# Fused adaLN attention plus GRU kernel: semaphore layout, work split across queues, schedule of the next batch's projection, and the output-projection weight

A Trainium2 kernel in raw Bass, reviewed for correctness before it was run.

## The reference

~~~python
import numpy as np
import jax
import jax.numpy as jnp
def _softmax(x, axis=-1):
    return jax.nn.softmax(x, axis=axis)
def _gelu(x):
    return jax.nn.gelu(x, approximate=True)
def _silu(x):
    return jax.nn.silu(x)
def _sigmoid(x):
    return jax.nn.sigmoid(x)
def _layernorm(x, axis=-1, eps=1e-05):
    m = jnp.mean(x, axis=axis, keepdims=True)
    v = jnp.var(x, axis=axis, keepdims=True)
    return (x - m) / jnp.sqrt(v + eps)
def _scatter_add(tgt, idx, src, axis=0):
    return tgt.at[idx].add(src)
def _segment_sum(src, seg, n):
    return jax.ops.segment_sum(src, seg, n)
kernel_name = 'mk_cond_resid_d2_seqx_r4_64bf8c'
def setup_inputs(seed: int=0):
    np.random.seed(seed)
    _w = jnp.asarray
    def _rec_inputs():
        import jax
        import jax.numpy as jnp
        _rk = jax.random.key(seed)
        x = -0.0003929 + 0.9999 * jax.random.normal(jax.random.fold_in(_rk, 1), (16, 256, 512), jnp.float32)
        _lenS = 256 - jax.random.randint(jax.random.fold_in(_rk, 7), (16,), 0, max(1, 256 // 4) + 1, jnp.int32)
        _lenS2 = 256 - jax.random.randint(jax.random.fold_in(_rk, 8), (16,), 0, max(1, 256 // 4) + 1, jnp.int32)
        cond_2048 = 0.00782532 + 1.00527 * jax.random.normal(jax.random.fold_in(_rk, 11), (16, 512), jnp.float32)
        return (x, cond_2048)
    x, cond_2048 = _rec_inputs()
    def _L0_cond_setup():
        import jax, jax.numpy as jnp
        import numpy as np
        HEADS = 16
        EPS = 1e-06
        def _rms_norm(x, g):
            xf = x.astype(jnp.float32)
            y = xf * jax.lax.rsqrt(jnp.mean(xf * xf, axis=-1, keepdims=True) + EPS)
            return y.astype(x.dtype) * g
        key = jax.random.key(seed)
        ks = jax.random.split(key, 6)
        b, n, dim, emb_dim = (4, 512, 512, 512)
        d_head = dim // HEADS
        return {'x': jax.random.normal(ks[0], (b, n, dim), jnp.float32), 'emb': jax.random.normal(ks[1], (b, 1, emb_dim), jnp.float32), 'W_emb': jax.random.normal(ks[2], (emb_dim, 2 * dim), jnp.float32) * emb_dim ** (-0.5), 'b_emb': jnp.zeros((2 * dim,), jnp.float32), 'g_norm': jnp.ones((dim,), jnp.float32), 'W_qkv': jax.random.normal(ks[3], (dim, 3 * dim), jnp.float32) * dim ** (-0.5), 'g_q': jnp.ones((d_head,), jnp.float32), 'g_k': jnp.ones((d_head,), jnp.float32), 'W_out': jax.random.normal(ks[4], (dim, dim), jnp.float32) * dim ** (-0.5)}
    _L0_cond_all = _L0_cond_setup()
    _L0_cond_in = {k: v for k, v in _L0_cond_all.items() if k in ('W_emb', 'b_emb', 'g_norm', 'W_qkv', 'g_q', 'g_k', 'W_out')}
    del _L0_cond_all
    def _L1_cond_setup():
        import jax, jax.numpy as jnp
        import numpy as np
        B, T, D = (16, 128, 512)
        key = jax.random.key(seed)
        k0, k1, k2, k3 = jax.random.split(key, 4)
        scale = 1.0 / np.sqrt(D)
        return {'initial_state': jax.random.normal(k0, (B, D), jnp.float32), 'inputs': jax.random.normal(k1, (B, T, D), jnp.float32), 'W_ih': jax.random.normal(k2, (D, 3 * D), jnp.float32) * scale, 'W_hh': jax.random.normal(k3, (D, 3 * D), jnp.float32) * scale, 'b_ih': jnp.zeros((3 * D,), jnp.float32), 'b_hh': jnp.zeros((3 * D,), jnp.float32)}
    _L1_cond_all = _L1_cond_setup()
    _L1_cond_in = {k: v for k, v in _L1_cond_all.items() if k in ('W_ih', 'W_hh', 'b_ih', 'b_hh')}
    del _L1_cond_all
    return {'x': x, 'cond_2048': cond_2048, 'L0_cond_W_emb': _L0_cond_in['W_emb'], 'L0_cond_b_emb': _L0_cond_in['b_emb'], 'L0_cond_g_norm': _L0_cond_in['g_norm'], 'L0_cond_W_qkv': _L0_cond_in['W_qkv'], 'L0_cond_g_q': _L0_cond_in['g_q'], 'L0_cond_g_k': _L0_cond_in['g_k'], 'L0_cond_W_out': _L0_cond_in['W_out'], 'L1_cond_W_ih': _L1_cond_in['W_ih'], 'L1_cond_W_hh': _L1_cond_in['W_hh'], 'L1_cond_b_ih': _L1_cond_in['b_ih'], 'L1_cond_b_hh': _L1_cond_in['b_hh']}
def reference(x, cond_2048, L0_cond_W_emb, L0_cond_b_emb, L0_cond_g_norm, L0_cond_W_qkv, L0_cond_g_q, L0_cond_g_k, L0_cond_W_out, L1_cond_W_ih, L1_cond_W_hh, L1_cond_b_ih, L1_cond_b_hh):
    import jax
    import jax.numpy as jnp
    def _L0_cond_ref(x, emb, W_emb, b_emb, g_norm, W_qkv, g_q, g_k, W_out):
        import jax, jax.numpy as jnp
        import numpy as np
        HEADS = 16
        EPS = 1e-06
        def _rms_norm(x, g):
            xf = x.astype(jnp.float32)
            y = xf * jax.lax.rsqrt(jnp.mean(xf * xf, axis=-1, keepdims=True) + EPS)
            return y.astype(x.dtype) * g
        b, n, dim = x.shape
        h = HEADS
        d = dim // h
        scale_shift = emb @ W_emb + b_emb
        scale, shift = jnp.split(scale_shift, 2, axis=-1)
        xn = _rms_norm(x, g_norm) * (1.0 + scale) + shift
        qkv = xn @ W_qkv
        qkv = qkv.reshape(b, n, 3, h, d)
        q, k, v = jnp.moveaxis(qkv, 2, 0)
        q = jnp.swapaxes(q, 1, 2)
        k = jnp.swapaxes(k, 1, 2)
        v = jnp.swapaxes(v, 1, 2)
        q = _rms_norm(q, g_q)
        k = _rms_norm(k, g_k)
        logits = jnp.einsum('bhqd,bhkd->bhqk', q, k) * d ** (-0.5)
        attn = jax.nn.softmax(logits, axis=-1)
        o = jnp.einsum('bhqk,bhkd->bhqd', attn, v)
        o = jnp.swapaxes(o, 1, 2).reshape(b, n, dim)
        return o + o @ W_out
    def _L1_cond_ref(initial_state, inputs, W_ih, W_hh, b_ih, b_hh):
        import jax, jax.numpy as jnp
        import numpy as np
        B, T, D = (16, 128, 512)
        def cell(h, x):
            gi = x @ W_ih + b_ih
            gh = h @ W_hh + b_hh
            i_r, i_z, i_n = jnp.split(gi, 3, axis=-1)
            h_r, h_z, h_n = jnp.split(gh, 3, axis=-1)
            r = jax.nn.sigmoid(i_r + h_r)
            z = jax.nn.sigmoid(i_z + h_z)
            n = jnp.tanh(i_n + r * h_n)
            h_new = (1.0 - z) * n + z * h
            return (h_new, h_new)
        xs = jnp.swapaxes(inputs, 0, 1)
        _, hs = jax.lax.scan(cell, initial_state, xs)
        return jnp.swapaxes(hs, 0, 1)
    x = x + _L0_cond_ref(x, cond_2048[:, None, :], L0_cond_W_emb, L0_cond_b_emb, L0_cond_g_norm, L0_cond_W_qkv, L0_cond_g_q, L0_cond_g_k, L0_cond_W_out)
    x = x + _L1_cond_ref(cond_2048, x, L1_cond_W_ih, L1_cond_W_hh, L1_cond_b_ih, L1_cond_b_hh)
    return x
_drawn_inputs = setup_inputs
def setup_inputs(seed=0):
    import zlib
    import numpy as np
    out = dict(_drawn_inputs(seed))
    spreads = {'L0_cond_b_emb': (0.0, 0.1),
     'L0_cond_g_norm': (1.0, 0.2),
     'L0_cond_g_q': (1.0, 0.6),
     'L0_cond_g_k': (1.0, 0.6),
     'L1_cond_b_ih': (0.0, 0.311),
     'L1_cond_b_hh': (0.0, 0.499)}
    factors = {}
    for name, (base, spread) in spreads.items():
        noise = np.random.default_rng([zlib.crc32(name.encode()), seed]).standard_normal(out[name].shape)
        drawn = base * np.exp(spread * noise) if base else spread * noise
        out[name] = jnp.asarray(drawn.astype(out[name].dtype))
    for name, factor in factors.items():
        out[name] = (out[name] * factor).astype(out[name].dtype)
    return out
~~~

## The kernel before

This version failed with a semaphore race:

~~~text
SemaphoreRace: PE (I-1753) waits for semaphore $100 s_lc >= 16, which can be met by SP (I-52) (incremented it to 16) and also by SP (I-63) (incremented it to 176): on hardware the wait may pass after either.
~~~

~~~python
from contextlib import ExitStack
import concourse.bass as bass
from concourse import mybir
F32 = mybir.dt.float32
ALU = mybir.AluOpType
ACT = mybir.ActivationFunctionType
AXX = mybir.AxisListType.X
NB = 16
T = 256
D = 512
NH = 16
DH = 32
KC = 4
ST = 8
NT = T // ST
EPS = 1e-6
class Sem:
    def __init__(self, handle):
        self.h = handle
        self.n = 0
    def up(self, k):
        self.n += k
        return (self, self.n)
class Queues:
    def __init__(self):
        self.q = {}
    def put(self, engine, fn, waits, sem, k):
        tok = sem.up(k) if sem is not None else None
        self.q.setdefault(engine, []).append((list(waits), fn, sem, k))
        return tok
    def emit(self, engine, eng):
        reached = {}
        for waits, fn, sem, k in self.q.get(engine, []):
            for tok in waits:
                if tok is None:
                    continue
                s, v = tok
                if reached.get(id(s), 0) < v:
                    eng.wait_ge(s.h, v)
                    reached[id(s)] = v
            ins = fn(eng)
            if sem is not None:
                ins.then_inc(sem.h, k)
def cond_resid_kernel(nc, x, cond, W_emb, b_emb, g_norm, W_qkv, g_q, g_k, W_out, W_ih, W_hh, b_ih, b_hh, out):
    scr = nc.dram_tensor("scr", [NT, 128, 4 * D], F32, kind="Internal").ap()
    with ExitStack() as ctx:
        def sb(name, shape):
            return ctx.enter_context(nc.sbuf_tensor(name, shape, F32))
        def sem(name):
            return Sem(ctx.enter_context(nc.semaphore(name)))
        Q = Queues()
        def pe(fn, *waits, inc=None):
            return Q.put("pe", fn, waits, inc, 1)
        def dve(fn, *waits, inc=None):
            return Q.put("dve", fn, waits, inc, 1)
        def act(fn, *waits, inc=None):
            return Q.put("act", fn, waits, inc, 1)
        before = [None]
        def pool(fn, *waits, inc):
            before[0] = Q.put("pool", fn, [before[0], *waits], inc, 1)
            return before[0]
        def dma(dst, src, *waits, inc):
            return Q.put("sp", lambda e: e.dma_start(dst, src), waits, inc, 16)
        oT = sb("oT", [128, KC, T, NB])
        wA = sb("wA", [128, KC, 3 * D])
        wout = sb("wout", [128, KC, D])
        wih = sb("wih", [128, KC, 3 * D])
        ident = sb("ident", [128, 128])
        Aff = sb("Aff", [128, KC, NB])
        Shf = sb("Shf", [128, KC, NB])
        condT = sb("condT", [128, KC, NB])
        cnat = oT[0:NB, 0, 0:32, :].rearrange("p t b -> p (t b)")
        vnat = oT[0:14, 0, 32:40, :].rearrange("p t b -> p (t b)")
        vT = sb("vT", [128, 14])
        bembc = vT[:, 0:8]
        gnc = vT[:, 8:12]
        gqk = vT[:, 12:14]
        gqs = sb("gqs", [128, 1])
        ssx = sb("ssx", [128, 2])
        msx = sb("msx", [128, 2])
        rx = sb("rx", [128, 2])
        ssq = sb("ssq", [128, 2, NH])
        msq = sb("msq", [128, 2, NH])
        rq = sb("rq", [128, 2, NH])
        mh = sb("mh", [128, NH])
        nmx = sb("nmx", [128, 2, 4])
        rsum = sb("rsum", [128, 2, 4])
        rinv = sb("rinv", [128, 2, 4])
        R = sb("R", [128, 20992])
        top = [0]
        def region(n):
            a = top[0]
            top[0] += n
            assert top[0] <= 20992
            return R[:, a:a + n]
        xb = region(1024).rearrange("p (i d) -> p i d", i=2)
        xnT = region(1024).rearrange("p (c t) -> p c t", c=KC)
        V = region(2048).rearrange("p (e i d) -> p e i d", e=2, i=2)
        raw = region(2048).rearrange("p (r d) -> p r d", r=4)
        sq = region(1024).rearrange("p (r d) -> p r d", r=2)
        qT = region(2048).rearrange("p (e c t) -> p e c t", e=2, c=KC)
        kT = region(512).rearrange("p (c t) -> p c t", c=KC)
        kbd = region(8192).rearrange("p (e c j t) -> p e c j t", e=2, c=KC, j=4)
        P = region(2048).rearrange("p (e j t) -> p e j t", e=2, j=4)
        PT = region(1024).rearrange("p (j k t) -> p j k t", j=4, k=2)
        rB = sb("rB", [128, 2, 128])
        rTs = sb("rTs", [128, 2, 128])
        wemb = kbd.rearrange("p e c j t -> p (e c j t)")[:, 0:KC * 2 * D].rearrange("p (c n) -> p c n", c=KC)
        top[0] = 0
        GI = region(8192).rearrange("p (e s g f) -> p e s g f", e=2, s=ST, g=4)
        outG = region(2048).rearrange("p (e s f) -> p e s f", e=2, s=ST)
        nat = region(4096).rearrange("p (e n) -> p e n", e=2)
        xnat = region(1024).rearrange("p (e n) -> p e n", e=2)
        x1T = region(1024).rearrange("p (e c t) -> p e c t", e=2, c=KC)
        bias = region(1536)
        bhh = outG.rearrange("p e s f -> p (e s f)")[:, 0:3 * D]
        hG = region(256).rearrange("p (e f) -> p e f", e=2)
        hT = region(128)
        bhn = region(128)
        tmp = region(128 * 9).rearrange("p (k f) -> p k f", k=9)
        v_ar, v_r, v_u, v_v, v_w, v_n, v_az, v_z, v_d = (tmp[:, k, :] for k in range(9))
        ps = ctx.enter_context(nc.psum_tensor("ps", [128, 8, 512], F32))
        pS = [ps[:, 2 * e:2 * e + 2, :].rearrange("p a (j t) -> p (a j) t", t=T) for e in range(2)]
        pP = ps[:, 4:6, :].rearrange("p a (j k t) -> p (a j) k t", j=2, k=2)
        pO = [ps[:, 6, 128 * e:128 * e + 128] for e in range(2)]
        pR = [ps[:, 6, 256 + 128 * e:384 + 128 * e] for e in range(2)]
        pM = ps[:, 7, :]
        s_lc = sem("s_lc")
        s_lwe = sem("s_lwe")
        s_lw = sem("s_lw")
        s_lwo = sem("s_lwo")
        s_lwh = sem("s_lwh")
        s_x = sem("s_x")
        s_id = sem("s_id")
        s_k0 = sem("s_k0")
        s_cT = sem("s_cT")
        s_cTs = sem("s_cTs")
        s_ss = sem("s_ss")
        s_aff = sem("s_aff")
        s_ssx = sem("s_ssx")
        s_rx = sem("s_rx")
        s_xs = sem("s_xs")
        s_xT = sem("s_xT")
        s_xn = sem("s_xn")
        s_qkv = sem("s_qkv")
        s_raw = sem("s_raw")
        s_sq = sem("s_sq")
        s_red = sem("s_red")
        s_rq = sem("s_rq")
        s_nrm = sem("s_nrm")
        s_qT = sem("s_qT")
        s_qTs = sem("s_qTs")
        s_kTs = sem("s_kTs")
        s_kbd = sem("s_kbd")
        s_v = sem("s_v")
        s_S = sem("s_S")
        s_mx = sem("s_mx")
        s_ex = sem("s_ex")
        s_ri = sem("s_ri")
        s_rb = sem("s_rb")
        s_P = sem("s_P")
        s_pa = sem("s_pa")
        s_pd = sem("s_pd")
        s_rT = sem("s_rT")
        s_pv = sem("s_pv")
        s_o = sem("s_o")
        t_c = dma(cnat, cond, inc=s_lc)
        t_we = dma(wemb, W_emb.rearrange("(c p) n -> p c n", p=128), inc=s_lwe)
        dma(vnat[0:8, :], b_emb.rearrange("(c p) -> c p", p=128), inc=s_lc)
        dma(vnat[8:12, :], g_norm.rearrange("(c p) -> c p", p=128), inc=s_lc)
        for j in range(4):
            dma(vnat[12:13, 32 * j:32 * j + 32], g_q.rearrange("(o p) -> o p", o=1), inc=s_lc)
            t_cs = dma(vnat[13:14, 32 * j:32 * j + 32], g_k.rearrange("(o p) -> o p", o=1), inc=s_lc)
        t_id0 = pool(lambda e: e.memset(ident[:, :], 0.0), inc=s_id)
        t_id = pool(lambda e: e.affine_select(out=ident[:, :], in_=ident[:, :], compare_op=ALU.not_equal, fill=1.0,
                                              base=0, pattern=[[-1, 128]], channel_multiplier=1), t_id0, inc=s_id)
        t_mh = pool(lambda e: e.memset(mh[:, :], -0.5), inc=s_id)
        xtok = {}
        def x_load(b):
            xtok["x"] = dma(xb, x[b].rearrange("(i p) d -> p i d", p=128), xtok.get("xT"), inc=s_x)
        def x_scale(b):
            for i in range(2):
                r = sqn[0] % 2
                sqn[0] += 1
                xtok["ssx"] = act(lambda e, i=i, r=r: e.activation(sq[:, r, :], xb[:, i, :], ACT.Square,
                                                                   accum_out=ssx[:, i:i + 1]),
                                  xtok["x"], sqfree.get(r), xtok.get("rx"), inc=s_ssx)
                sqfree[r] = xtok["ssx"]
            t = pool(lambda e: e.tensor_scalar(msx[:, :], ssx[:, :], 1.0 / D, EPS, ALU.mult, ALU.add),
                     xtok["ssx"], xtok.get("rx"), inc=s_rx)
            xtok["rx"] = pool(lambda e: e.tensor_tensor(rx[:, :], msx[:, :], mh[:, 0:2], ALU.pow),
                              t, t_mh, xtok.get("xs"), inc=s_rx)
            for i in range(2):
                xtok["xs"] = dve(lambda e, i=i: e.tensor_scalar(xb[:, i, :], xb[:, i, :], rx[:, i:i + 1], None, ALU.mult),
                                 xtok["rx"], inc=s_xs)
        misc = {"free": []}
        def x_transpose(b, half):
            v = pM.rearrange("p (c t) -> p c t", c=2)
            waits = [xtok["xs"], t_id, *misc["free"]]
            for k in range(2):
                for i in range(2):
                    c = 2 * half + k
                    last = k == 1 and i == 1
                    tok = pe(lambda e, k=k, i=i, c=c: e.transpose(v[:, k, 128 * i:128 * i + 128],
                                                                  xb[:, i, 128 * c:128 * c + 128], ident[:, :]),
                             *waits, inc=s_xT if last else None)
            if half:
                xtok["xT"] = tok
            for k in range(2):
                c = 2 * half + k
                xtok["xn"] = dve(lambda e, k=k, c=c: e.tensor_scalar(xnT[:, c, :], v[:, k, :], Aff[:, c, b:b + 1],
                                                                     Shf[:, c, b:b + 1], ALU.mult, ALU.add),
                                 tok, t_aff, xtok.get("qkv"), inc=s_xn)
            misc["free"] = [xtok["xn"]]
        sqn = [0]
        sqfree = {}
        rawn = [0]
        rawfree = {}
        redfree = {}
        gtok = {}
        ready = {}
        kready = {}
        used = {}
        def project(b, i, g):
            waits = [xtok["xn"], t_w, *misc["free"]]
            for c in range(KC):
                tok = pe(lambda e, c=c: e.matmul(pM[:, :], xnT[:, c, 128 * i:128 * i + 128],
                                                 wA[:, c, g * D:(g + 1) * D], start=(c == 0), stop=(c == KC - 1)),
                         *waits, inc=s_qkv if c == KC - 1 else None)
            xtok["qkv"] = tok
            if g == 2:
                t = act(lambda e: e.copy(V[:, b % 2, i, :], pM[:, :]), tok, used.get(("pv", b - 2)), inc=s_v)
                ready.setdefault(b, []).append(t)
                misc["free"] = [t]
                return
            r = rawn[0] % 4
            rawn[0] += 1
            t1 = act(lambda e: e.copy(raw[:, r, :], pM[:, :]), tok, rawfree.get(r), inc=s_raw)
            z = sqn[0] % 2
            sqn[0] += 1
            t2 = act(lambda e: e.activation(sq[:, z, :], pM[:, :], ACT.Square), tok, sqfree.get(z), inc=s_sq)
            misc["free"] = [t1, t2]
            z2 = r % 2
            t3 = dve(lambda e: e.tensor_reduce(ssq[:, z2, :], sq[:, z, :].rearrange("p (h d) -> p h d", d=DH), AXX,
                                               ALU.add), t2, redfree.get(z2), inc=s_red)
            sqfree[z] = t3
            t4 = pool(lambda e: e.tensor_scalar(msq[:, z2, :], ssq[:, z2, :], 1.0 / DH, EPS, ALU.mult, ALU.add),
                      t3, redfree.get(z2), inc=s_rq)
            t5 = pool(lambda e: e.tensor_tensor(rq[:, z2, :], msq[:, z2, :], mh[:, :], ALU.pow), t4, t_mh,
                      redfree.get(("n", z2)), inc=s_rq)
            redfree[z2] = t5
            rv = raw[:, r, :].rearrange("p (h d) -> p h d", d=DH)
            t6 = dve(lambda e: e.tensor_tensor(rv, rv, rq[:, z2, :].unsqueeze(2).to_broadcast([128, NH, DH]), ALU.mult),
                     t1, t5, inc=s_nrm)
            redfree[("n", z2)] = t6
            gtok[(b, i, g)] = (r, t6)
        def turn(b, i, g):
            r, t6 = gtok.pop((b, i, g))
            v = pM.rearrange("p (c t) -> p c t", c=KC)
            waits = [t6, t_id, *misc["free"]]
            for c in range(KC):
                tok = pe(lambda e, c=c: e.transpose(v[:, c, :], raw[:, r, 128 * c:128 * c + 128], ident[:, :]),
                         *waits, inc=s_qT if c == KC - 1 else None)
            rawfree[r] = tok
            if g == 0:
                t = dve(lambda e: e.tensor_scalar(qT[:, b % 2, :, 128 * i:128 * i + 128], v, gqs[:, 0:1], None, ALU.mult),
                        tok, t_gq, used.get(("S", b - 2)), inc=s_qTs)
                ready.setdefault(b, []).append(t)
                misc["free"] = [t]
                return
            t = act(lambda e: e.copy(kT, v), tok, kready.get("kbd"), inc=s_kTs)
            misc["free"] = [t]
            for j in range(4):
                t2 = pool(lambda e, j=j: e.tensor_copy(kbd[32 * j:32 * j + 32, b % 2, :, j, 128 * i:128 * i + 128],
                                                       kT[32 * j:32 * j + 32, :, :]),
                          t, t_kz, used.get(("S", b - 2)), inc=s_kbd)
            kready["kbd"] = t2
            ready.setdefault(b, []).append(t2)
        NU = NB * 8
        at = {}
        def unit(U):
            return U // 8, (U % 8) // 2, U % 2
        def a_scores(U):
            b, c, i = unit(U)
            e2 = U % 2
            for h in range(2):
                tok = pe(lambda e, h=h: e.matmul(ps[:, 2 * e2 + h, :], qT[:, b % 2, c, 128 * i:128 * i + 128],
                                                 kbd[:, b % 2, c, 2 * h:2 * h + 2, :].rearrange("p j t -> p (j t)"),
                                                 start=True, stop=True),
                         *ready[b], at.get(("ex", U - 2)), inc=s_S if h else None)
            at[("S", U)] = tok
            if U % 8 == 7:
                used[("S", b)] = tok
            at[("mx", U)] = dve(lambda e: e.tensor_reduce(nmx[:, e2, :], pS[e2], AXX, ALU.max, negate=True),
                                tok, at.get(("ex", U - 2)), inc=s_mx)
        def a_exp(U):
            e2 = U % 2
            for j in range(4):
                tok = act(lambda e, j=j: e.activation(P[:, e2, j, :], pS[e2][:, j, :], ACT.Exp, bias=nmx[:, e2, j:j + 1],
                                                      accum_out=rsum[:, e2, j:j + 1]),
                          at[("mx", U)], at.get(("T", U - 2)), at.get(("ri", U - 2)), inc=s_ex if j == 3 else None)
            at[("ex", U)] = tok
            at[("ri", U)] = dve(lambda e: e.reciprocal(rinv[:, e2, :], rsum[:, e2, :]), tok, at.get(("rb", U - 2)), inc=s_ri)
            at[("rb", U)] = pool(lambda e: e.tensor_copy(rB[:, e2, :].rearrange("p (j d) -> p j d", j=4),
                                                         rinv[:, e2, :].unsqueeze(2).to_broadcast([128, 4, DH])),
                                 at[("ri", U)], at.get(("rT", U - 2)), inc=s_rb)
        def a_turn(U):
            e2 = U % 2
            for j in range(4):
                for k in range(2):
                    tok = pe(lambda e, j=j, k=k: e.transpose(pP[:, j, k, :], P[:, e2, j, 128 * k:128 * k + 128], ident[:, :]),
                             at[("ex", U)], at.get(("pa", U - 1)), at.get(("pd", U - 1)),
                             inc=s_P if (j, k) == (3, 1) else None)
            at[("T", U)] = tok
            at[("rT", U)] = pe(lambda e: e.transpose(pR[e2], rB[:, e2, :], ident[:, :]), at[("rb", U)], at.get(("rc", U - 1)), at.get(("o", U - 1)), inc=s_rT)
            at[("pa", U)] = act(lambda e: e.copy(PT[:, 0:2, :, :], pP[:, 0:2, :, :]), at[("T", U)], at.get(("pv", U - 1)),
                                inc=s_pa)
            at[("pd", U)] = dve(lambda e: e.tensor_copy(PT[:, 2:4, :, :], pP[:, 2:4, :, :]), at[("T", U)],
                                at.get(("pv", U - 1)), inc=s_pd)
            at[("rc", U)] = act(lambda e: e.copy(rTs[:, e2, :], pR[e2]), at[("rT", U)], at.get(("o", U - 2)), inc=s_pa)
        def a_out(U):
            b, c, i = unit(U)
            e2 = U % 2
            for k in range(2):
                for j in range(4):
                    h = 4 * c + j
                    tok = pe(lambda e, j=j, k=k, h=h: e.matmul(pO[e2][32 * j:32 * j + 32, :],
                                                               V[:, b % 2, k, 32 * h:32 * h + 32], PT[:, j, k, :],
                                                               start=(k == 0), stop=(k == 1)),
                             at[("rc", U)], at[("pd", U)], at.get(("o", U - 1)),
                             inc=s_pv if (j, k) == (3, 1) else None)
            at[("pv", U)] = tok
            if U % 8 == 7:
                used[("pv", b)] = tok
            at[("o", U)] = dve(lambda e: e.tensor_tensor(oT[:, c, 128 * i:128 * i + 128, b], pO[e2], rTs[:, e2, :], ALU.mult),
                               tok, at[("rc", U)], inc=s_o)
        x_load(0)
        t_w = dma(wA[:, :, :], W_qkv.rearrange("(c p) n -> p c n", p=128), inc=s_lw)
        for c in range(KC):
            t_cT = pe(lambda e, c=c: e.transpose(pM[:, NB * c:NB * c + NB], cnat[:, 128 * c:128 * c + 128],
                                                 ident[0:NB, 0:NB]),
                      t_c, t_cs, t_id, inc=s_cT if c == KC - 1 else None)
        t_vT = pe(lambda e: e.transpose(pM[:, 128:142], vnat, ident[0:14, 0:14]), t_cs, inc=s_cT)
        t_vTs = dve(lambda e: e.tensor_copy(vT[:, :], pM[:, 128:142]), t_vT, inc=s_cTs)
        t_cTs = dve(lambda e: e.tensor_copy(condT[:, :, :], pM[:, 0:KC * NB].rearrange("p (c b) -> p c b", c=KC)),
                    t_cT, inc=s_cTs)
        pss = ps[:, 6, 0:2 * KC * NB].rearrange("p (m b) -> p m b", b=NB)
        for m in range(2 * KC):
            for c in range(KC):
                t_ss = pe(lambda e, m=m, c=c: e.matmul(pss[:, m, :], wemb[:, c, 128 * m:128 * m + 128], condT[:, c, :],
                                                       start=(c == 0), stop=(c == KC - 1)),
                          t_cTs, t_we, inc=s_ss if (m, c) == (2 * KC - 1, KC - 1) else None)
        t_a = dve(lambda e: e.tensor_tensor(Aff[:, :, :], pss[:, 0:KC, :],
                                            vT[:, 0:KC].unsqueeze(2).to_broadcast([128, KC, NB]), ALU.add),
                  t_ss, t_vTs, inc=s_aff)
        dve(lambda e: e.tensor_tensor(Shf[:, :, :], pss[:, KC:2 * KC, :],
                                      vT[:, KC:2 * KC].unsqueeze(2).to_broadcast([128, KC, NB]), ALU.add), inc=s_aff)
        t_gq0 = dve(lambda e: e.tensor_scalar(gqs[:, :], vT[:, 12:13], float(DH) ** -0.5, None, ALU.mult), inc=s_aff)
        t_gq = dve(lambda e: e.tensor_tensor(gqs[:, :], gqs[:, :], vT[:, 13:14], ALU.mult), t_gq0, inc=s_aff)
        t_aff = dve(lambda e: e.scalar_tensor_tensor(out=Aff[:, :, :], in0=Aff[:, :, :], scalar=1.0,
                                                     in1=gnc.unsqueeze(2).to_broadcast([128, KC, NB]),
                                                     op0=ALU.add, op1=ALU.mult), t_a, inc=s_aff)
        t_kz = pool(lambda e: e.memset(kbd, 0.0), t_ss, inc=s_k0)
        misc["free"] = [t_cTs]
        x_scale(0)
        x_transpose(0, 0)
        x_transpose(0, 1)
        x_load(1)
        t_wo = dma(wout[:, :, :], W_out.rearrange("(c p) n -> p c n", p=128), inc=s_lwo)
        t_wi = dma(wih[:, :, :], W_ih.rearrange("(c p) n -> p c n", p=128), inc=s_lwo)
        for i in range(2):
            project(0, i, 1)
            project(0, i, 0)
        project(0, 0, 2)
        turn(0, 0, 1)
        turn(0, 0, 0)
        project(0, 1, 2)
        x_scale(1)
        x_transpose(1, 0)
        x_transpose(1, 1)
        turn(0, 1, 1)
        turn(0, 1, 0)
        def slots(b):
            n, m = b + 1, b + 2
            s = {}
            if n < NB:
                s = {0: [lambda: project(n, 0, 1)], 2: [lambda: project(n, 0, 0)], 4: [lambda: project(n, 1, 1)],
                     5: [lambda: turn(n, 0, 1)], 6: [lambda: project(n, 1, 0)], 7: [lambda: turn(n, 0, 0)],
                     8: [lambda: project(n, 0, 2)], 10: [lambda: project(n, 1, 2)], 11: [lambda: turn(n, 1, 1)],
                     13: [lambda: turn(n, 1, 0)]}
            if m < NB:
                s.setdefault(0, []).insert(0, lambda: x_load(m))
                s.setdefault(6, []).append(lambda: x_scale(m))
                s.setdefault(12, []).append(lambda: x_transpose(m, 0))
                s.setdefault(14, []).append(lambda: x_transpose(m, 1))
            return s
        a_scores(0)
        a_exp(0)
        for U in range(NU):
            b = U // 8
            s = slots(b)
            u = U % 8
            if U + 1 < NU:
                a_scores(U + 1)
            if U:
                a_out(U - 1)
            for f in s.get(2 * u, []):
                f()
            a_turn(U)
            if U + 1 < NU:
                a_exp(U + 1)
            for f in s.get(2 * u + 1, []):
                f()
        a_out(NU - 1)
        t_A = [at[("o", NU - 1)], at[("ex", NU - 1)], at[("pv", NU - 1)], at[("pa", NU - 1)], at[("rc", NU - 1)],
               kready["kbd"], used[("S", NB - 1)]]
        s_bl = sem("s_bl")
        s_bz = sem("s_bz")
        s_b0 = sem("s_b0")
        s_xl = sem("s_xl")
        s_op = sem("s_op")
        s_x1 = sem("s_x1")
        s_1T = sem("s_1T")
        s_1c = sem("s_1c")
        s_g = sem("s_g")
        s_gb = sem("s_gb")
        s_st = sem("s_st")
        s_gl = sem("s_gl")
        s_rn = sem("s_rn")
        s_z = sem("s_z")
        s_ar = sem("s_ar")
        s_tr = sem("s_tr")
        s_u = sem("s_u")
        s_w = sem("s_w")
        s_n = sem("s_n")
        s_d = sem("s_d")
        s_az = sem("s_az")
        s_tz = sem("s_tz")
        s_h = sem("s_h")
        s_hT = sem("s_hT")
        s_hc = sem("s_hc")
        s_og = sem("s_og")
        s_out = sem("s_out")
        t_wh = dma(wA[:, :, :], W_hh.rearrange("(c p) n -> p c n", p=128), xtok["qkv"], inc=s_lwh)
        whh = wA[:, :, :].rearrange("p c (g n) -> p c g n", g=3)
        x_v = x.rearrange("b (t s) d -> t s b d", s=ST)
        bt = {}
        def load_x(tt):
            for s in range(ST):
                bt[("xl", tt)] = dma(xnat[16 * s:16 * s + 16, tt % 2, :], x_v[tt, s], *t_A, bt.get(("x1", tt - 2)), inc=s_xl)
        load_x(0)
        dma(bias, b_ih.rearrange("(o n) -> o n", o=1).to_broadcast([128, 3 * D]), *t_A, inc=s_bl)
        dma(bhh, b_hh.rearrange("(o n) -> o n", o=1).to_broadcast([128, 3 * D]), *t_A, inc=s_bl)
        for j in range(4):
            t_bl = dma(bhn[32 * j:32 * j + 32, :],
                       b_hh[2 * D + 128 * j:2 * D + 128 * j + 128].rearrange("(o n) -> o n", o=1).to_broadcast([32, 128]),
                       *t_A, inc=s_bl)
        t_hz = pool(lambda e: e.memset(hG, 0.0), *t_A, inc=s_bz)
        t_hz = pool(lambda e: e.memset(hT, 0.0), inc=s_bz)
        t_gz = pool(lambda e: e.memset(GI, 0.0), inc=s_bz)
        for j in range(4):
            t_h0 = dma(hG[32 * j:32 * j + 16, 1, :], cond[:, 128 * j:128 * j + 128], t_hz, inc=s_b0)
        s_bias = sem("s_bias")
        t_bias = dve(lambda e: e.tensor_tensor(bias[:, 0:2 * D], bias[:, 0:2 * D], bhh[:, 0:2 * D], ALU.add),
                     t_bl, *t_A, inc=s_bias)
        bt[("hc", -1)] = act(lambda e: e.copy(hT.rearrange("p (c b) -> p c b", c=KC)[:, :, 0:NB], condT[:, :, :]), t_hz,
                             inc=s_hc)
        bt[("h", -1)] = t_h0
        F = [ps[:, 3, :], ps[:, 4, :], ps[:, 5, :]]
        ffree = {}
        fn = [0]
        def filler_bank():
            k = fn[0] % 2
            fn[0] += 1
            return k
        def f_out(tt, c):
            if c == 0:
                bt["ob"] = filler_bank()
            k = bt["ob"]
            tok = pe(lambda e: e.matmul(F[k], oT[:, c, ST * tt:ST * tt + ST, :].rearrange("p s b -> p (s b)"),
                                        wout[:, c, :], start=(c == 0), stop=(c == KC - 1)),
                     *t_A, t_wo1, ffree.get(k), inc=s_op if c == KC - 1 else None)
            if c == KC - 1:
                t = dve(lambda e: e.tensor_tensor(nat[:, tt % 2, 3 * D:4 * D], F[k], xnat[:, tt % 2, :], ALU.add), tok,
                        bt[("xl", tt)], bt.get(("st", tt - 2)), bt.get(("1T", tt - 2)), inc=s_x1)
                ffree[k] = t
                bt[("x1", tt)] = t
                if tt + 2 < NT:
                    load_x(tt + 2)
        def f_turn(tt):
            v = F[2].rearrange("p (c t) -> p c t", c=KC)
            for c in range(KC):
                tok = pe(lambda e, c=c: e.transpose(v[:, c, :], nat[:, tt % 2, 3 * D + 128 * c:3 * D + 128 * c + 128],
                                                    ident[:, :]),
                         bt[("x1", tt)], bt.get(("1c", tt - 1)), inc=s_1T if c == KC - 1 else None)
            bt[("1T", tt)] = tok
            bt[("1c", tt)] = act(lambda e: e.copy(x1T[:, tt % 2, :, :], v), tok, bt.get(("gi", tt - 2)), inc=s_1c)
        def f_gate(tt, g, c):
            if c == 0:
                bt["gb"] = filler_bank()
            k = bt["gb"]
            tok = pe(lambda e: e.matmul(F[k], x1T[:, tt % 2, c, :], wih[:, c, g * D:(g + 1) * D], start=(c == 0),
                                        stop=(c == KC - 1)),
                     bt[("1c", tt)], t_wi, ffree.get(k), inc=s_g if c == KC - 1 else None)
            if c == KC - 1:
                t = dve(lambda e: e.tensor_tensor(nat[:, tt % 2, g * D:(g + 1) * D], F[k], bias[:, g * D:(g + 1) * D], ALU.add),
                        tok, t_bias, bt.get(("st", tt - 2)), inc=s_gb)
                ffree[k] = t
                bt[("gi", tt)] = tok
                if g == 2:
                    bt[("st", tt)] = dma(scr[tt], nat[:, tt % 2, :], t, bt[("x1", tt)], inc=s_st)
        def load_g(tt, *waits):
            v = scr[tt].rearrange("(s b) (g j f) -> j b s g f", s=ST, g=4, j=4)
            for j in range(4):
                for s in range(ST):
                    bt[("gl", tt)] = dma(GI[32 * j:32 * j + 16, tt % 2, s, :, :], v[j, :, s], bt[("st", tt)], t_gz, *waits,
                                         inc=s_gl)
        def step(t, fill):
            tt, s = t // ST, t % ST
            e2 = tt % 2
            gi = GI[:, e2, s, :, :]
            hp, hn = hG[:, (t + 1) % 2, :], hG[:, t % 2, :]
            for c in range(KC):
                for j in range(4):
                    t_rn = pe(lambda e, c=c, j=j: e.matmul(ps[32 * j:32 * j + 32, 0, 0:256], hT[:, 32 * c:32 * c + 32],
                                                           whh[:, c, 0:3:2, 128 * j:128 * j + 128],
                                                           start=(c == 0), stop=(c == KC - 1)),
                              bt[("hc", t - 1)], t_wh, *(t_A if t == 0 else []), bt.get(("u", t - 1)),
                              inc=s_rn if (c, j) == (KC - 1, 3) else None)
            for c in range(KC):
                for j in range(4):
                    t_zz = pe(lambda e, c=c, j=j: e.matmul(ps[32 * j:32 * j + 32, 1, 0:128], hT[:, 32 * c:32 * c + 32],
                                                           whh[:, c, 1, 128 * j:128 * j + 128],
                                                           start=(c == 0), stop=(c == KC - 1)),
                              bt.get(("az", t - 1)), inc=s_z if (c, j) == (KC - 1, 3) else None)
            t_a1 = dve(lambda e: e.tensor_tensor(v_ar, ps[:, 0, 0:128], gi[:, 0, :], ALU.add), t_rn, bt[("gl", tt)],
                       bt.get(("tr", t - 1)), inc=s_ar)
            bt[("tr", t)] = act(lambda e: e.activation(v_r, v_ar, ACT.Tanh, scale=0.5), t_a1, bt.get(("v", t - 1)), inc=s_tr)
            bt[("u", t)] = dve(lambda e: e.tensor_tensor(v_u, ps[:, 0, 128:256], bhn, ALU.add), t_bl, bt.get(("v", t - 1)),
                               inc=s_u)
            bt[("v", t)] = dve(lambda e: e.scalar_tensor_tensor(out=v_v, in0=v_r, scalar=1.0, in1=v_u, op0=ALU.add,
                                                                op1=ALU.mult), bt[("tr", t)], bt[("u", t)], inc=s_u)
            t_w1 = dve(lambda e: e.scalar_tensor_tensor(out=v_w, in0=v_v, scalar=0.5, in1=gi[:, 2, :], op0=ALU.mult,
                                                        op1=ALU.add), bt[("v", t)], bt.get(("n", t - 1)), inc=s_w)
            bt[("n", t)] = act(lambda e: e.activation(v_n, v_w, ACT.Tanh), t_w1, bt.get(("h", t - 1)), inc=s_n)
            bt[("az", t)] = dve(lambda e: e.tensor_tensor(v_az, ps[:, 1, 0:128], gi[:, 1, :], ALU.add), t_zz,
                                bt.get(("tz", t - 1)), inc=s_az)
            bt[("tz", t)] = act(lambda e: e.activation(v_z, v_az, ACT.Tanh, scale=0.5), bt[("az", t)], inc=s_tz)
            t_d1 = dve(lambda e: e.tensor_tensor(v_d, hp, v_n, ALU.subtract), bt[("n", t)], bt[("h", t - 1)], inc=s_d)
            t_d2 = dve(lambda e: e.scalar_tensor_tensor(out=v_d, in0=v_z, scalar=1.0, in1=v_d, op0=ALU.add, op1=ALU.mult),
                       t_d1, bt[("tz", t)], inc=s_d)
            bt[("h", t)] = dve(lambda e: e.scalar_tensor_tensor(out=hn, in0=v_d, scalar=0.5, in1=v_n, op0=ALU.mult,
                                                                op1=ALU.add),
                               t_d2, bt.get(("hT", t - 2)), bt.get(("og", t - 2)), inc=s_h)
            for f in fill:
                f()
            if t < T - 1:
                bt[("hT", t)] = pe(lambda e: e.transpose(ps[:, 2, 0:128], hn, ident[:, :]), bt[("h", t)],
                                   bt.get(("hc", t - 1)), inc=s_hT)
                bt[("hc", t)] = act(lambda e: e.copy(hT, ps[:, 2, 0:128]), bt[("hT", t)], inc=s_hc)
            bt[("og", t)] = pool(lambda e: e.tensor_tensor(outG[:, e2, s, :], hn, gi[:, 3, :], ALU.add), bt[("h", t)],
                                 bt[("gl", tt)], t_bias, bt.get(("out", tt - 2)), inc=s_og)
            if s == ST - 1:
                o_v = out.rearrange("b (t s) (j f) -> t j b s f", s=ST, j=4)
                for j in range(4):
                    bt[("out", tt)] = dma(o_v[tt, j], outG[32 * j:32 * j + 16, e2, :, :], bt[("og", t)], inc=s_out)
                if tt + 2 < NT:
                    load_g(tt + 2, bt[("og", t)], bt[("az", t)], bt[("h", t)])
        t_wo1 = t_wi
        load_x(1)
        for tt in range(2):
            for c in range(KC):
                f_out(tt, c)
            f_turn(tt)
            for g in range(3):
                for c in range(KC):
                    f_gate(tt, g, c)
            load_g(tt)
        for c in range(KC):
            f_out(2, c)
        f_turn(2)
        for tt in range(NT):
            gates = [lambda g=g, c=c: f_gate(tt + 2, g, c) for g in range(3) for c in range(KC)] if tt + 2 < NT else []
            outs = ([lambda c=c: f_out(tt + 3, c) for c in range(KC)] + [lambda: f_turn(tt + 3)]) if tt + 3 < NT else []
            plan = [gates[0:2], gates[2:4], gates[4:6], gates[6:8], gates[8:10], gates[10:12], outs[0:2], outs[2:4]]
            for s in range(ST):
                step(ST * tt + s, plan[s] + (outs[4:5] if s == 7 else []))
        block = ctx.enter_context(nc.Block())
        @block.sync
        def _(eng):
            Q.emit("sp", eng)
            eng.wait_ge(s_out.h, s_out.n)
            eng.wait_ge(s_st.h, s_st.n)
        @block.tensor
        def _(eng):
            Q.emit("pe", eng)
        @block.vector
        def _(eng):
            Q.emit("dve", eng)
        @block.scalar
        def _(eng):
            Q.emit("act", eng)
        @block.gpsimd
        def _(eng):
            Q.emit("pool", eng)
_INS = ['x', 'cond_2048', 'L0_cond_W_emb', 'L0_cond_b_emb', 'L0_cond_g_norm', 'L0_cond_W_qkv', 'L0_cond_g_q',
        'L0_cond_g_k', 'L0_cond_W_out', 'L1_cond_W_ih', 'L1_cond_W_hh', 'L1_cond_b_ih', 'L1_cond_b_hh']
_OUTS = [((16, 256, 512), 'float32')]
def kernel(**inputs):
    import numpy as _np
    import concourse.bacc as _bacc
    from concourse import mybir as _mybir
    from concourse.bass_utils import run_bass_kernel_spmd as _run
    nc = _bacc.Bacc("TRN2", target_bir_lowering=False, num_devices=1)
    arrays, args = {}, []
    for name in _INS:
        a = _np.ascontiguousarray(inputs[name])
        arrays[f"in_{name}_dram"] = a
        args.append(nc.dram_tensor(f"in_{name}_dram", a.shape, _mybir.dt.from_np(a.dtype), kind="ExternalInput").ap())
    for i, (shape, dtype) in enumerate(_OUTS):
        dt = _mybir.dt.from_np(_np.dtype(dtype))
        args.append(nc.dram_tensor(f"out_{i}_dram", shape, dt, kind="ExternalOutput").ap())
    cond_resid_kernel(nc, *args)
    r = _run(nc, [arrays], core_ids=[0])
    got = tuple(r.results[0][f"out_{i}_dram"] for i in range(len(_OUTS)))
    return got[0]
~~~

## The change

The change gives each in-flight DMA stream an unambiguous completion count. The constants are waited for by their final count only, and the x, scratch-store, gate-load and output streams each get one semaphore per buffer parity. It also lightens GpSimd by building the block-diagonal keys with DMAs and broadcasting the softmax reciprocal on the Vector engine. The statistics and the scaling steps are split so that the next batch's projection fits between attention units. The identity is folded into `W_out`, so that one matmul yields `o + o @ W_out`.

~~~diff
--- before.py
+++ after.py
@@ -163,9 +163,9 @@
         s_pd = sem("s_pd")
         s_rT = sem("s_rT")
         s_pv = sem("s_pv")
         s_o = sem("s_o")
-        t_c = dma(cnat, cond, inc=s_lc)
+        dma(cnat, cond, inc=s_lc)
         t_we = dma(wemb, W_emb.rearrange("(c p) n -> p c n", p=128), inc=s_lwe)
         dma(vnat[0:8, :], b_emb.rearrange("(c p) -> c p", p=128), inc=s_lc)
         dma(vnat[8:12, :], g_norm.rearrange("(c p) -> c p", p=128), inc=s_lc)
         for j in range(4):
@@ -177,9 +177,9 @@
         t_mh = pool(lambda e: e.memset(mh[:, :], -0.5), inc=s_id)
         xtok = {}
         def x_load(b):
             xtok["x"] = dma(xb, x[b].rearrange("(i p) d -> p i d", p=128), xtok.get("xT"), inc=s_x)
-        def x_scale(b):
+        def x_square(b):
             for i in range(2):
                 r = sqn[0] % 2
                 sqn[0] += 1
                 xtok["ssx"] = act(lambda e, i=i, r=r: e.activation(sq[:, r, :], xb[:, i, :], ACT.Square,
@@ -189,8 +189,9 @@
             t = pool(lambda e: e.tensor_scalar(msx[:, :], ssx[:, :], 1.0 / D, EPS, ALU.mult, ALU.add),
                      xtok["ssx"], xtok.get("rx"), inc=s_rx)
             xtok["rx"] = pool(lambda e: e.tensor_tensor(rx[:, :], msx[:, :], mh[:, 0:2], ALU.pow),
                               t, t_mh, xtok.get("xs"), inc=s_rx)
+        def x_scale(b):
             for i in range(2):
                 xtok["xs"] = dve(lambda e, i=i: e.tensor_scalar(xb[:, i, :], xb[:, i, :], rx[:, i:i + 1], None, ALU.mult),
                                  xtok["rx"], inc=s_xs)
         misc = {"free": []}
@@ -248,8 +249,11 @@
                       t3, redfree.get(z2), inc=s_rq)
             t5 = pool(lambda e: e.tensor_tensor(rq[:, z2, :], msq[:, z2, :], mh[:, :], ALU.pow), t4, t_mh,
                       redfree.get(("n", z2)), inc=s_rq)
             redfree[z2] = t5
+            gtok[(b, i, g)] = (r, z2, t1, t5)
+        def normalize(b, i, g):
+            r, z2, t1, t5 = gtok[(b, i, g)]
             rv = raw[:, r, :].rearrange("p (h d) -> p h d", d=DH)
             t6 = dve(lambda e: e.tensor_tensor(rv, rv, rq[:, z2, :].unsqueeze(2).to_broadcast([128, NH, DH]), ALU.mult),
                      t1, t5, inc=s_nrm)
             redfree[("n", z2)] = t6
@@ -270,11 +274,10 @@
                 return
             t = act(lambda e: e.copy(kT, v), tok, kready.get("kbd"), inc=s_kTs)
             misc["free"] = [t]
             for j in range(4):
-                t2 = pool(lambda e, j=j: e.tensor_copy(kbd[32 * j:32 * j + 32, b % 2, :, j, 128 * i:128 * i + 128],
-                                                       kT[32 * j:32 * j + 32, :, :]),
-                          t, t_kz, used.get(("S", b - 2)), inc=s_kbd)
+                t2 = dma(kbd[32 * j:32 * j + 32, b % 2, :, j, 128 * i:128 * i + 128], kT[32 * j:32 * j + 32, :, :],
+                         t, t_kz, used.get(("S", b - 2)), inc=s_kbd)
             kready["kbd"] = t2
             ready.setdefault(b, []).append(t2)
         NU = NB * 8
         at = {}
@@ -300,9 +303,9 @@
                                                       accum_out=rsum[:, e2, j:j + 1]),
                           at[("mx", U)], at.get(("T", U - 2)), at.get(("ri", U - 2)), inc=s_ex if j == 3 else None)
             at[("ex", U)] = tok
             at[("ri", U)] = dve(lambda e: e.reciprocal(rinv[:, e2, :], rsum[:, e2, :]), tok, at.get(("rb", U - 2)), inc=s_ri)
-            at[("rb", U)] = pool(lambda e: e.tensor_copy(rB[:, e2, :].rearrange("p (j d) -> p j d", j=4),
+            at[("rb", U)] = dve(lambda e: e.tensor_copy(rB[:, e2, :].rearrange("p (j d) -> p j d", j=4),
                                                          rinv[:, e2, :].unsqueeze(2).to_broadcast([128, 4, DH])),
                                  at[("ri", U)], at.get(("rT", U - 2)), inc=s_rb)
         def a_turn(U):
             e2 = U % 2
@@ -338,9 +341,9 @@
         t_w = dma(wA[:, :, :], W_qkv.rearrange("(c p) n -> p c n", p=128), inc=s_lw)
         for c in range(KC):
             t_cT = pe(lambda e, c=c: e.transpose(pM[:, NB * c:NB * c + NB], cnat[:, 128 * c:128 * c + 128],
                                                  ident[0:NB, 0:NB]),
-                      t_c, t_cs, t_id, inc=s_cT if c == KC - 1 else None)
+                      t_cs, t_id, inc=s_cT if c == KC - 1 else None)
         t_vT = pe(lambda e: e.transpose(pM[:, 128:142], vnat, ident[0:14, 0:14]), t_cs, inc=s_cT)
         t_vTs = dve(lambda e: e.tensor_copy(vT[:, :], pM[:, 128:142]), t_vT, inc=s_cTs)
         t_cTs = dve(lambda e: e.tensor_copy(condT[:, :, :], pM[:, 0:KC * NB].rearrange("p (c b) -> p c b", c=KC)),
                     t_cT, inc=s_cTs)
@@ -361,39 +364,53 @@
                                                      in1=gnc.unsqueeze(2).to_broadcast([128, KC, NB]),
                                                      op0=ALU.add, op1=ALU.mult), t_a, inc=s_aff)
         t_kz = pool(lambda e: e.memset(kbd, 0.0), t_ss, inc=s_k0)
         misc["free"] = [t_cTs]
+        x_square(0)
         x_scale(0)
         x_transpose(0, 0)
         x_transpose(0, 1)
         x_load(1)
         t_wo = dma(wout[:, :, :], W_out.rearrange("(c p) n -> p c n", p=128), inc=s_lwo)
         t_wi = dma(wih[:, :, :], W_ih.rearrange("(c p) n -> p c n", p=128), inc=s_lwo)
-        for i in range(2):
-            project(0, i, 1)
-            project(0, i, 0)
+        x_square(1)
+        project(0, 0, 1)
+        project(0, 0, 0)
+        normalize(0, 0, 1)
+        project(0, 1, 1)
+        turn(0, 0, 1)
+        normalize(0, 0, 0)
+        project(0, 1, 0)
+        turn(0, 0, 0)
+        normalize(0, 1, 1)
         project(0, 0, 2)
-        turn(0, 0, 1)
-        turn(0, 0, 0)
+        turn(0, 1, 1)
+        normalize(0, 1, 0)
         project(0, 1, 2)
+        turn(0, 1, 0)
         x_scale(1)
         x_transpose(1, 0)
         x_transpose(1, 1)
-        turn(0, 1, 1)
-        turn(0, 1, 0)
         def slots(b):
             n, m = b + 1, b + 2
-            s = {}
+            s = {k: [] for k in range(16)}
+            def place(k, f, *a):
+                s[k].append(lambda: f(*a))
+            if m < NB:
+                place(0, x_load, m)
             if n < NB:
-                s = {0: [lambda: project(n, 0, 1)], 2: [lambda: project(n, 0, 0)], 4: [lambda: project(n, 1, 1)],
-                     5: [lambda: turn(n, 0, 1)], 6: [lambda: project(n, 1, 0)], 7: [lambda: turn(n, 0, 0)],
-                     8: [lambda: project(n, 0, 2)], 10: [lambda: project(n, 1, 2)], 11: [lambda: turn(n, 1, 1)],
-                     13: [lambda: turn(n, 1, 0)]}
+                order = [(0, 1), (0, 0), (1, 1), (1, 0)]
+                for k, (i, g) in enumerate(order):
+                    place(2 * k + 2, normalize, n, i, g)
+                    place(2 * k + 3, turn, n, i, g)
+                    place(2 * k, project, n, i, g)
+                place(8, project, n, 0, 2)
+                place(10, project, n, 1, 2)
             if m < NB:
-                s.setdefault(0, []).insert(0, lambda: x_load(m))
-                s.setdefault(6, []).append(lambda: x_scale(m))
-                s.setdefault(12, []).append(lambda: x_transpose(m, 0))
-                s.setdefault(14, []).append(lambda: x_transpose(m, 1))
+                place(6, x_square, m)
+                place(10, x_scale, m)
+                place(12, x_transpose, m, 0)
+                place(14, x_transpose, m, 1)
             return s
         a_scores(0)
         a_exp(0)
         for U in range(NU):
@@ -416,17 +433,17 @@
                kready["kbd"], used[("S", NB - 1)]]
         s_bl = sem("s_bl")
         s_bz = sem("s_bz")
         s_b0 = sem("s_b0")
-        s_xl = sem("s_xl")
+        s_xl = [sem("s_xl0"), sem("s_xl1")]
         s_op = sem("s_op")
         s_x1 = sem("s_x1")
         s_1T = sem("s_1T")
         s_1c = sem("s_1c")
         s_g = sem("s_g")
         s_gb = sem("s_gb")
-        s_st = sem("s_st")
-        s_gl = sem("s_gl")
+        s_st = [sem("s_st0"), sem("s_st1")]
+        s_gl = [sem("s_gl0"), sem("s_gl1")]
         s_rn = sem("s_rn")
         s_z = sem("s_z")
         s_ar = sem("s_ar")
         s_tr = sem("s_tr")
@@ -439,16 +456,16 @@
         s_h = sem("s_h")
         s_hT = sem("s_hT")
         s_hc = sem("s_hc")
         s_og = sem("s_og")
-        s_out = sem("s_out")
+        s_out = [sem("s_out0"), sem("s_out1")]
         t_wh = dma(wA[:, :, :], W_hh.rearrange("(c p) n -> p c n", p=128), xtok["qkv"], inc=s_lwh)
         whh = wA[:, :, :].rearrange("p c (g n) -> p c g n", g=3)
         x_v = x.rearrange("b (t s) d -> t s b d", s=ST)
         bt = {}
         def load_x(tt):
             for s in range(ST):
-                bt[("xl", tt)] = dma(xnat[16 * s:16 * s + 16, tt % 2, :], x_v[tt, s], *t_A, bt.get(("x1", tt - 2)), inc=s_xl)
+                bt[("xl", tt)] = dma(xnat[16 * s:16 * s + 16, tt % 2, :], x_v[tt, s], *t_A, bt.get(("x1", tt - 2)), inc=s_xl[tt % 2])
         load_x(0)
         dma(bias, b_ih.rearrange("(o n) -> o n", o=1).to_broadcast([128, 3 * D]), *t_A, inc=s_bl)
         dma(bhh, b_hh.rearrange("(o n) -> o n", o=1).to_broadcast([128, 3 * D]), *t_A, inc=s_bl)
         for j in range(4):
@@ -507,15 +524,15 @@
                         tok, t_bias, bt.get(("st", tt - 2)), inc=s_gb)
                 ffree[k] = t
                 bt[("gi", tt)] = tok
                 if g == 2:
-                    bt[("st", tt)] = dma(scr[tt], nat[:, tt % 2, :], t, bt[("x1", tt)], inc=s_st)
+                    bt[("st", tt)] = dma(scr[tt], nat[:, tt % 2, :], t, bt[("x1", tt)], inc=s_st[tt % 2])
         def load_g(tt, *waits):
             v = scr[tt].rearrange("(s b) (g j f) -> j b s g f", s=ST, g=4, j=4)
             for j in range(4):
                 for s in range(ST):
                     bt[("gl", tt)] = dma(GI[32 * j:32 * j + 16, tt % 2, s, :, :], v[j, :, s], bt[("st", tt)], t_gz, *waits,
-                                         inc=s_gl)
+inc=s_gl[tt % 2])
         def step(t, fill):
             tt, s = t // ST, t % ST
             e2 = tt % 2
             gi = GI[:, e2, s, :, :]
@@ -562,12 +579,15 @@
                                  bt[("gl", tt)], t_bias, bt.get(("out", tt - 2)), inc=s_og)
             if s == ST - 1:
                 o_v = out.rearrange("b (t s) (j f) -> t j b s f", s=ST, j=4)
                 for j in range(4):
-                    bt[("out", tt)] = dma(o_v[tt, j], outG[32 * j:32 * j + 16, e2, :, :], bt[("og", t)], inc=s_out)
+                    bt[("out", tt)] = dma(o_v[tt, j], outG[32 * j:32 * j + 16, e2, :, :], bt[("og", t)], inc=s_out[tt % 2])
                 if tt + 2 < NT:
                     load_g(tt + 2, bt[("og", t)], bt[("az", t)], bt[("h", t)])
-        t_wo1 = t_wi
+        s_wi = sem("s_wi")
+        for c in range(KC):
+            t_wo1 = dve(lambda e, c=c: e.tensor_tensor(wout[:, c, 128 * c:128 * c + 128], wout[:, c, 128 * c:128 * c + 128],
+                                                       ident[:, :], ALU.add), t_wi, t_id, inc=s_wi)
         load_x(1)
         for tt in range(2):
             for c in range(KC):
                 f_out(tt, c)
@@ -588,10 +608,10 @@
         block = ctx.enter_context(nc.Block())
         @block.sync
         def _(eng):
             Q.emit("sp", eng)
-            eng.wait_ge(s_out.h, s_out.n)
-            eng.wait_ge(s_st.h, s_st.n)
+            for z in (*s_out, *s_st):
+                eng.wait_ge(z.h, z.n)
         @block.tensor
         def _(eng):
             Q.emit("pe", eng)
         @block.vector
~~~

## The check

The check is the build for the chip, then a run in the instruction-level simulator with its race detector on. The run must end, and the outputs must be finite and agree with the reference within bounds. The ways it can end:

A. it passes
B. a data race: two accesses to the same memory (SBUF, PSUM or DRAM) that nothing orders, a PSUM bank conflict among them
C. a semaphore race: a wait that different increments can meet, or an increment or clear that is not ordered with a wait and can change what the wait sees
D. deadlock or hang: instructions wait on each other for ever, whether the build finds the cycle, the simulator stops, or the run times out
E. NaN or inf turns up in an output or on the way
F. wrong values: finite, but they differ from the reference by more than the check allows
G. a read of memory that was never written or still holds another tile's data, or an access out of bounds
H. the build refuses the kernel: no space, an operand or instruction that the hardware rules do not allow, or a check of the builder such as low-precision accumulation
I. the chip stops the program with an error

## The review, before the run

The earlier run stopped at the first PE wait, so nothing after that wait has been exercised. The whole chain has to be checked.

**DMA semaphores**
- `s_lc`: 11 DMAs, 176 in all. Only `t_cs` (176) is waited for now, so every DMA is needed.
- `s_lwo`: only `t_wi` (32, both loads) is used. `s_bl` (96) and `s_b0` (64) are likewise waited for only at their totals.
- `s_x`: `x_load` waits for `xT` of the previous batch, which follows the ACT wait on the previous load. One DMA is in flight at a time.
- `s_xl[p]`: 8 DMAs per tile. `load_x(tt+2)` waits for `x1(tt)`, which waited for the full count.
- `s_st[p]`: the DVE writes feeding store tt wait for `("st", tt - 2)`.
- `s_gl[p]`: 32 DMAs (512) per tile. `load_g(tt+2)` waits for the last `og`, `az` and `h`, all after the DVE and Pool waits on tile tt.
- `s_out[p]`: Pool's `og` waits for `("out", tt - 2)` before the next group of that parity.

**Least trusted place: `s_kbd`, now four DMAs per `turn`**
- PE waits for 64(2n+1) and then 64(2n+2) through `ready[b]`, possibly with the second batch in flight.
- The second batch needs the ACT copy `e.copy(kT, v)`, which waits for `kready.get("kbd")`. Its increments therefore come after the first batch reached its total.
- The same wait stops `kT` from being overwritten while a DMA reads it.
- `kbd` reuse waits for `used[("S", b-2)]`, and the zero fill is covered by `t_kz`. Source and destination are both [32, 4, 128].

**Split helpers**
- `project` leaves `(r, z2, t1, t5)`, `normalize` replaces it with `(r, t6)`, and `turn` pops it. Slots 2k, 2k+2 and 2k+3 keep that order.
- `rq[z2]` is rewritten two projections later. By then `normalize` for that parity is already queued, in the prologue and in the slots, so `redfree[("n", z2)]` is the right token.
- `ready[n]` is complete by slot 10, before `a_scores` of batch n at the top of the last unit.
- `x_transpose(m, 0)` in slot 12 follows `project(n, 1, 2)` in slot 10, so `xnT` is free.
- `rx` is rewritten only after `xs`.

**Deadlock**
- Every wait names a token already queued, and each engine runs in queue order. The queueing order is thus a valid execution order, SP's blocking waits included.

**PSUM**
- Bank 6 is serial: `rT(U)` waits for `rc(U-1)` and `o(U-1)`, `pv(U)` for `rc(U)`, `o(U)` for `pv(U)`.
- Banks 4 and 5 are read by ACT and DVE separately and refilled after `pa` and `pd`.
- Bank 7 is guarded by `misc["free"]`.
- In the recurrence, bank 0 waits for `u(t-1)`, bank 1 for `az(t-1)`, bank 2 for `hc(t-1)`, banks 3 and 4 for `ffree`, bank 5 for `1c`.
- The accumulations at `32 * j` use different quadrants. The Trainium skill's PSUM page makes the start clear per bank and quadrant, so they do not erase each other.

**Region reuse**
- `t_A` holds the last `o`, `ex`, `pv`, `pa`, `rc`, key DMA and score matmul. It covers every first-phase user of `R`.
- `bhh` shares bytes with `outG`, and `og` waits for `t_bias`.

**Uninitialised data**
- `GI`, `hG` and `hT` are zeroed before the partial loads, so padding rows stay finite. All 14 rows of `vnat` are filled.

**Numerics**
- Adding `ident` at `wout[:, c, 128 * c:128 * c + 128]` hits row and column 128c+p, which gives I + W_out. `f_out` waits for `t_wo1`.
- Tanh half-angle gates match the sigmoids, and `bhn` is inside the reset product.

**Build**
- About 73 semaphores and 211 KB of SBUF per partition, with no new tensors.

Chances: A 0.74, B 0.06, C 0.08, D 0.02, E 0.02, F 0.04, G 0.01, H 0.02, I 0.01.

Forecast: A

## The result

The version passed the check.

## Why

The earlier try gives one hard fact. PE waited for `s_lc >= 16`, which I-52 could meet and so could another of the constant loads. That wait came from `t_c`, the count after the first DMA only. `s_lc` receives 1 + 1 + 1 + 8 = 11 DMAs, or 176. The transposes now wait for `t_cs, t_id` only, and `t_cs` is 176. Nothing but all eleven loads can reach it.

**Parity semaphores.** `load_x(0)` and `load_x(1)` can both be in flight, so on one semaphore the DVE wait for 128 could have been met by a mixture of the two. With `inc=s_xl[tt % 2]` each tile has its own 128. `load_x(tt + 2)` waits for `x1(tt)`, which waited for that full count. The gate loads follow the same pattern with 4 × 8 × 16 = 512 per tile: `load_g(1)` does not wait for `load_g(0)`, so one shared semaphore would have been ambiguous. `s_out[tt % 2]` counts 64 per tile, and Pool's `og` waits for `bt.get(("out", tt - 2))` before that parity is written again. For the scratch stores the split looks stricter than needed, because SP waits for `st(tt)` in `load_g(tt)` before the next store is issued. The earlier version had one `s_st`, but it stopped before that part could be judged.

**Key copies as DMAs.** `s_kbd` is still one semaphore, and PE waits for intermediate multiples of 64. This holds because `kT` is single: `e.copy(kT, v), tok, kready.get("kbd")` makes ACT wait for the earlier four DMAs before it produces the input of the next four. Their increments therefore start after the earlier total. Dropping that token, or doubling `kT` without splitting `s_kbd`, would bring the `s_lc` fault back and, in the first case, let ACT overwrite a DMA source that may still be read (not run).

**Reciprocal on the Vector engine.** `rB` now reads `rinv` straight after the `reciprocal` on the same engine. The token `at[("ri", U)]` orders the two. Reuse of `rB` waits for `rT(U-2)`.

**Split of projection and scaling.** `gtok` holds four values after `project` and two after `normalize`. The slots put `normalize` at 2k+2 and `turn` at 2k+3. A `turn` queued first would fail in Python on unpacking. `rq[z2]` is rewritten only after `redfree.get(("n", z2))`, and that `normalize` is queued before the second next projection. `place` takes its function and arguments as parameters, so its `lambda: f(*a)` does not see a later loop value.

**Output projection.** `f_out` adds only `xnat` to the matmul result. The reference needs `o + o @ W_out`. The earlier `t_wo1 = t_wi` put no `o` into the sum, so that version would have missed the term; it stopped before values were compared. The new loop adds `ident` to row 128c+p, column 128c+p, after `t_wi` (32, both loads), and PE waits for the last of the four adds.

**Accumulation.** Interleaved groups in banks 0, 1 and 6 write partitions `32 * j` on, one quadrant each, so one start does not clear another group's bits.

The runs do not settle which changes beyond the `s_lc` wait were needed; the reference shows that the `ident` addition was. They came together, and no run has just one left out.

## On a chip

The pass leaves the accuracy of `Exp` and `Tanh` on a chip open: the Trainium skill's ScalarE page describes them as piecewise cubic tables with per-function error budgets, and nothing shown says how the simulator evaluates them. The recurrence feeds its own result back over 256 steps, as `step` shows, so small differences have room to grow. Nothing shown covers run time on a chip.

## The review in hindsight

The forecast was right. The deciding step was the one on `s_kbd`, the only stream that moved to DMA and kept a single semaphore. The review asked what orders the second batch of four after the first and found it in the ACT copy that "waits for `kready.get("kbd")`". The same question, put to `s_xl`, `s_gl` and `s_out`, was answered with one or more tokens each time.

One omission is worth noting. The review rightly checked that adding `ident` gives I + W_out, but did not say that the earlier version left `o` out altogether. Setting `t_wo1 = t_wi` beside the reference's `return o + o @ W_out` shows it. The addition supplies a missing term, while the intent presents it as a way to use one matmul. The verdict was not affected.

## What to carry to other kernels

When several DMAs share a semaphore, a wait below the total is safe only if every later increment is ordered after that count was reached; otherwise wait for the total, or give each buffer in flight its own semaphore and check that the next transfers on that semaphore are ordered after a wait for the earlier full count. The Trainium skill's DMA page gives the hardware reason: the engines of one DMA finish independently, so a later transfer's increments can fill an earlier one's count. When a copy moves from a compute engine to a DMA queue, look for the token that keeps its batches apart. A version that stopped at an early wait says nothing about its values, so compare the whole formula with the reference again.
